# Attention softmax division split into column quarters spread over four score tiles, with the PSUM ring banks assigned by a simulated free list

A Trainium2 kernel in raw Bass, reviewed for correctness before it was run.

## The reference

~~~python
import numpy as np
import jax
import jax.numpy as jnp
def _softmax(x, axis=-1):
    return jax.nn.softmax(x, axis=axis)
def _gelu(x):
    return jax.nn.gelu(x, approximate=True)
def _silu(x):
    return jax.nn.silu(x)
def _sigmoid(x):
    return jax.nn.sigmoid(x)
def _layernorm(x, axis=-1, eps=1e-05):
    m = jnp.mean(x, axis=axis, keepdims=True)
    v = jnp.var(x, axis=axis, keepdims=True)
    return (x - m) / jnp.sqrt(v + eps)
def _scatter_add(tgt, idx, src, axis=0):
    return tgt.at[idx].add(src)
def _segment_sum(src, seg, n):
    return jax.ops.segment_sum(src, seg, n)
kernel_name = 'mk_prb_d1_jaxref_r4_80b870'
def setup_inputs(seed: int=0):
    np.random.seed(seed)
    _w = jnp.asarray
    def _L0_attn_setup():
        import jax, jax.numpy as jnp
        import numpy as np
        HEADS = 32
        key = jax.random.key(seed)
        ks = jax.random.split(key, 5)
        H = 1024
        B, S = (2, 512)
        w_scale = 1.0 / np.sqrt(H)
        return {'x': jax.random.normal(ks[0], (B, S, H), dtype=jnp.float32), 'attn_qkvw': jax.random.normal(ks[1], (H, 3 * H), dtype=jnp.float32) * w_scale, 'attn_qkvb': jax.random.normal(ks[2], (3 * H,), dtype=jnp.float32) * 0.02, 'attn_ow': jax.random.normal(ks[3], (H, H), dtype=jnp.float32) * w_scale, 'attn_ob': jax.random.normal(ks[4], (H,), dtype=jnp.float32) * 0.02}
    _L0_attn_in = _L0_attn_setup()
    def _L0_ffn_setup():
        import jax, jax.numpy as jnp
        import numpy as np
        IN_F = 1024
        OUT_F = 1024
        RANK = 8
        NUM_EXPERTS = 64
        TOP_K = 16
        ROUTER_DIM = 16
        ALPHA = 32
        SCALING = ALPHA / TOP_K
        BOTTLENECK = NUM_EXPERTS * RANK
        key = jax.random.key(seed)
        ks = jax.random.split(key, 5)
        x = jax.random.normal(ks[0], (4, 1024, IN_F), dtype=jnp.float32)
        bound_a = float(np.sqrt(6.0 / IN_F))
        A_w = jax.random.uniform(ks[1], (BOTTLENECK, IN_F), jnp.float32, -bound_a, bound_a)
        B_w = jax.random.normal(ks[2], (OUT_F, BOTTLENECK), dtype=jnp.float32) * 0.02
        Wq_w = jax.random.normal(ks[3], (ROUTER_DIM, IN_F), dtype=jnp.float32) * 0.02
        keys = jax.random.normal(ks[4], (NUM_EXPERTS, ROUTER_DIM), dtype=jnp.float32) * 0.01
        return {'x': x, 'A_w': A_w, 'B_w': B_w, 'Wq_w': Wq_w, 'keys': keys}
    _L0_ffn_in = _L0_ffn_setup()
    _d = {'L0_attn_x': _L0_attn_in['x'], 'L0_attn_attn_qkvw': _L0_attn_in['attn_qkvw'], 'L0_attn_attn_qkvb': _L0_attn_in['attn_qkvb'], 'L0_attn_attn_ow': _L0_attn_in['attn_ow'], 'L0_attn_attn_ob': _L0_attn_in['attn_ob'], 'L0_ffn_A_w': _L0_ffn_in['A_w'], 'L0_ffn_B_w': _L0_ffn_in['B_w'], 'L0_ffn_Wq_w': _L0_ffn_in['Wq_w'], 'L0_ffn_keys': _L0_ffn_in['keys']}
    _x0 = _d['L0_attn_x']
    _d['L0_attn_x'] = jax.random.normal(jax.random.fold_in(jax.random.key(seed), 1), (1, 2048, 1024), dtype=_x0.dtype)
    del _x0
    return _d
def reference(L0_attn_x, L0_attn_attn_qkvw, L0_attn_attn_qkvb, L0_attn_attn_ow, L0_attn_attn_ob, L0_ffn_A_w, L0_ffn_B_w, L0_ffn_Wq_w, L0_ffn_keys):
    def _L0_attn_ref(x, attn_qkvw, attn_qkvb, attn_ow, attn_ob):
        import jax, jax.numpy as jnp
        import numpy as np
        HEADS = 32
        B, S, H = x.shape
        hd = H // HEADS
        scale = 1.0 / np.sqrt(hd)
        qkv = x @ attn_qkvw + attn_qkvb
        qkv = qkv.reshape(B, S, 3, HEADS, hd)
        q = jnp.transpose(qkv[:, :, 0], (0, 2, 1, 3))
        k = jnp.transpose(qkv[:, :, 1], (0, 2, 1, 3))
        v = jnp.transpose(qkv[:, :, 2], (0, 2, 1, 3))
        scores = jnp.einsum('bhqd,bhkd->bhqk', q, k) * scale
        probs = jax.nn.softmax(scores, axis=-1)
        ctx = jnp.einsum('bhqk,bhkd->bhqd', probs, v)
        ctx = jnp.transpose(ctx, (0, 2, 1, 3)).reshape(B, S, H)
        return ctx @ attn_ow + attn_ob
    def _L0_ffn_ref(x, A_w, B_w, Wq_w, keys):
        import jax, jax.numpy as jnp
        import numpy as np
        IN_F = 1024
        OUT_F = 1024
        RANK = 8
        NUM_EXPERTS = 64
        TOP_K = 16
        ROUTER_DIM = 16
        ALPHA = 32
        SCALING = ALPHA / TOP_K
        BOTTLENECK = NUM_EXPERTS * RANK
        q = jnp.einsum('bsd,rd->bsr', x, Wq_w)
        scores = jnp.einsum('bsr,er->bse', q, keys)
        top_vals, top_idx = jax.lax.top_k(scores, TOP_K)
        top_w = jax.nn.softmax(top_vals, axis=-1)
        gate = jnp.sum(jax.nn.one_hot(top_idx, NUM_EXPERTS, dtype=top_w.dtype) * top_w[..., None], axis=-2)
        z = jnp.einsum('bsd,nd->bsn', x, A_w)
        z = z.reshape(*z.shape[:-1], NUM_EXPERTS, RANK)
        z_gated = (z * gate[..., None]).reshape(*z.shape[:-2], BOTTLENECK)
        out = jnp.einsum('bsn,on->bso', z_gated, B_w) * SCALING
        return out
    x = L0_attn_x
    xn = _layernorm(x, axis=-1)
    x = x + _L0_attn_ref(xn, L0_attn_attn_qkvw, L0_attn_attn_qkvb, L0_attn_attn_ow, L0_attn_attn_ob) + _L0_ffn_ref(xn, L0_ffn_A_w, L0_ffn_B_w, L0_ffn_Wq_w, L0_ffn_keys)
    return x
_drawn_inputs = setup_inputs
def setup_inputs(seed=0):
    import zlib
    import numpy as np
    out = dict(_drawn_inputs(seed))
    spreads = {}
    factors = {'L0_attn_attn_qkvb': 2.833, 'L0_attn_attn_ob': 2.885}
    for name, (base, spread) in spreads.items():
        noise = np.random.default_rng([zlib.crc32(name.encode()), seed]).standard_normal(out[name].shape)
        drawn = base * np.exp(spread * noise) if base else spread * noise
        out[name] = jnp.asarray(drawn.astype(out[name].dtype))
    for name, factor in factors.items():
        out[name] = (out[name] * factor).astype(out[name].dtype)
    return out
~~~

## The kernel before

This version passed the check below.

Parts that the change does not touch are left out, as marked.

~~~python
from contextlib import ExitStack
import concourse.bass as bass
from concourse import mybir
F32 = mybir.dt.float32
F32R = mybir.dt.float32r
ALU = mybir.AluOpType
ACT = mybir.ActivationFunctionType
AX_X = mybir.AxisListType.X
P = 128
T = 2048
D = 1024
HEADS = 32
HD = D // HEADS
SCALE = HD ** -0.5
EPS = 1e-5
KT = D // P
TT = T // P
NQ = 512
QB = T // NQ
CHUNK = NQ // P
EXPERTS = 64
RANK = 8
BOTTLENECK = EXPERTS * RANK
ROUTER = 16
SCALING = 2.0
LOWEST = -3.0e38
ROUTER_BLOCK = 0
QK_BLOCKS = 2 * D // P
Z_BLOCKS = BOTTLENECK // P
Z0 = 1 + QK_BLOCKS
BLOCKS = Z0 + Z_BLOCKS
WROW = KT * P + 1
WSLOT = (KT * P // HD + 1) * HD
V_TILES = 8
V_GROUPS = (D // NQ) * (TT // V_TILES)
V_STEPS = V_GROUPS * KT
V_SLOTS = 4
PACK = 3 * HD
BASE_TILE = 0
CHAIN_TILES = [3, 6, 9, 12, 14]
POOL_TILES = [1, 2, 4, 5, 7, 8, 10, 11, 13, 15]
POOL_ORDER = [2, 3, 4, 5, 6, 7, 8, 9, 10, 11, 12, 13, 15, 14]
LAST_CHAIN_TILES = [3, 6, 9]
LAST_POOL_TILES = [1, 2, 4, 5, 7, 8, 10]
LAST_POOL_ORDER = [2, 3, 4, 5, 6, 7, 8, 9, 10]
LAST_ONES_TILES = [11, 12, 13, 14, 15]
LAST = HEADS - 1
SLOTS = 3
RING = 8
LEAD = 4
TRANSPOSED_AT = TT - LEAD + 1
WIDE_FROM = (HEADS - 2, TT - LEAD)
MERGED_AFTER = 2
SUMS_AT = 8
OUT_KT = KT + Z_BLOCKS
READY_KT = OUT_KT - 1
FIRST_KT = 4
EARLY = 6
def wait(eng, sem, value):
    if isinstance(value, int) and value <= 0:
        return
    eng.wait_ge(sem, value)
def project_inputs(nc, x, wcat, wv, vb, keys_t, qk_scr, v_scr, gate_scr, cz_scr, ehi, qk0, part_max0):
    with ExitStack() as ctx:
        def sb(name, shape, dt=F32):
            return ctx.enter_context(nc.sbuf_tensor(name, shape, dt))
        def sem(name):
            return ctx.enter_context(nc.semaphore(name))
        xhi = sb("xhi", [P, KT, T], F32R)
        xlo = sb("xlo", [P, KT, T], F32R)
# ... lines 71 to 74 left out
        stage = sb("stage", [P, 2 * T])
        ident = sb("ident", [P, P])
        keys = sb("keys", [ROUTER, EXPERTS])
        vbias = sb("vbias", [P, D])
# ... lines 79 to 85 left out
        ps = ctx.enter_context(nc.psum_tensor("ps_a", [P, 8, NQ], F32))
# ... lines 87 to 154 left out
        QK_STORED = 32 * QK_BLOCKS // 2
        V_STORED = 16 * V_GROUPS
# ... lines 157 to 169 left out
        def _(sp):
# ... lines 171 to 177 left out
            def store_qk(blk, u):
                row = (blk - 1) * P
                for part, ev in ((0, ehi), (1, elo)):
                    sp.dma_start(qk_scr[part, bass.ds(row, P), :], ev[:, u, :]).then_inc(stored[u], 16)
            for t in range(CHUNK):
                sp.dma_start(x_in[:, t, :], x[t * P:(t + 1) * P, :]).then_inc(x_loaded[t], 16)
# ... lines 184 to 250 left out
            sp.wait_ge(neg0_ready, 1)
            sp.dma_start(qp0[PACK:PACK + 1, :].bitcast(F32), neg_max0[:, :]).then_inc(negmax0_loaded, 16)
            sp.wait_ge(negmax0_loaded, 16)
            for u in range(2):
                sp.wait_ge(stored[u], QK_STORED + V_STORED + 32 * Z_BLOCKS // 2)
        @block.gpsimd
        def _(pool):
            pool.memset(ident[:, :], 0.0).then_inc(ident_done, 1)
            pool.wait_ge(ident_done, 1)
            pool.affine_select(out=ident[:, :], in_=ident[:, :], compare_op=ALU.not_equal, fill=1.0,
# ... lines 261 to 276 left out
            pool.wait_ge(stored[1], QK_STORED)
            pool.memset(kp0[PACK:PACK + 1, :].bitcast(F32), 1.0).then_inc(ones0_done, 1)
            pool.wait_ge(ones0_done, 1)
        @block.tensor
        def _(pe):
            pe.wait_ge(ident_done, 2)
            def transpose_x(c, half):
                for t in (2 * half, 2 * half + 1):
                    n = CHUNK * c + t
                    pe.wait_ge(xn_ready, n + 1)
                    wait(pe, xlo_done, n - 1)
                    for k in range(KT):
                        last = pe.transpose(ps[:, 4 + 2 * (t % 2) + k // 4, (k % 4) * P:(k % 4 + 1) * P],
# ... lines 290 to 301 left out
            def qk_block(u, blk):
                pe.wait_ge(wlo_done, blk + 1)
                for nb in range(QB):
                    wait(pe, lo_done, quarter(blk - 1, nb))
                    project((u + 1) % 2, nb)
            def first_block(blk, c):
# ... lines 308 to 353 left out
            def maximum0(t, b):
                n = QB * t + b
                if n == 0:
                    pe.wait_ge(kq0_loaded, 16 * 6)
                    pe.wait_ge(v_taken, V_TILES * V_GROUPS)
                wait(pe, max0_free, n - 3)
                pe.matmul(ps[:, bank0(t, b), :], qp0[0:PACK, t * P:(t + 1) * P], kp0[0:PACK, b * NQ:(b + 1) * NQ],
                          start=True, stop=True).then_inc(max0_ready, 1)
            for z in range(Z_BLOCKS):
                blk = Z0 + z
# ... lines 364 to 381 left out
            pe.wait_ge(max0_free, QB * TT)
            pe.transpose(ps[0:TT, 4, 0:P], row_max0[:, :], ident[:, :]).then_inc(flip0_ready, 1)
        @block.scalar
        def _(act):
            def round_w(blk, slot, loads):
                act.wait_ge(w_loaded[slot], 16 * loads)
                wait(act, mm_ready, product(blk - 2, 3) if not isinstance(blk, int) or blk >= 2 else 0)
                act.activation(whi[:, slot, :], wraw[:, slot, 0:KT * P], ACT.Copy).then_inc(whi_done, 1)
            def deviation(c, half):
                for t in (2 * half, 2 * half + 1):
# ... lines 392 to 414 left out
            def round_v(n):
# ... lines 416 to 418 left out
                else:
                    act.wait_ge(v_ready, v_step(n - V_SLOTS))
                act.activation(v_slot(whi, n), v_slot(wraw, n), ACT.Copy).then_inc(vhi_done, 1)
            for u, blk in pair(0):
                for nb in range(QB):
# ... lines 424 to 452 left out
        def _(dve):
            def normalise(c, half):
                for t in (2 * half, 2 * half + 1):
                    n = CHUNK * c + t
# ... lines 457 to 463 left out
                    dve.wait_ge(mean_done, n + 1)
                    dve.tensor_scalar(mv[:, t, 1:2], mv[:, t, 1:2], EPS, None, ALU.add).then_inc(var_ready, 1)
                for t in (2 * half, 2 * half + 1):
                    n = CHUNK * c + t
                    dve.wait_ge(std_ready, n + 1)
                    dve.reciprocal(std[:, t, 1:2], std[:, t, 0:1]).then_inc(rstd_done, 1)
                    dve.wait_ge(rstd_done, n + 1)
                    wait(dve, xt_ready, n - CHUNK + 1)
                    dve.tensor_scalar(xn[:, t, :], x_in[:, t, :], mv[:, t, 0:1], std[:, t, 1:2],
                                      ALU.subtract, ALU.mult).then_inc(xn_ready, 1)
            def rest_x(c, half):
                for t in (2 * half, 2 * half + 1):
# ... lines 476 to 504 left out
            def done(ins):
                steps[0] += 1
                ins.then_inc(top_step, 1)
            def before():
                dve.wait_ge(top_step, steps[0])
            dve.wait_ge(score_ready, 1)
# ... lines 511 to 555 left out
            for b in range(Z_BLOCKS):
# ... lines 557 to 559 left out
                for nb in range(QB):
                    for t, n in maxima0(QB * b + nb):
                        dve.wait_ge(max0_ready, QB * t + n + 1)
                        dve.tensor_reduce(part_max0[:, t, n:n + 1], ps[:, bank0(t, n), :], AX_X, ALU.max) \
                            .then_inc(max0_free, 1)
                    if (b, nb) == (Z_BLOCKS - 1, QB - 1):
                        dve.wait_ge(max0_free, QB * TT)
                        dve.tensor_reduce(row_max0[:, :], part_max0[:, :, :], AX_X, ALU.max).then_inc(rowmax0_ready, 1)
                    c = slice(nb * NQ, (nb + 1) * NQ)
                    dve.wait_ge(mm_ready, quarter(blk, nb))
                    dve.tensor_tensor(elo[:, u, c], ps[:, nb, :], gates[:, u, c], ALU.mult).then_inc(lo_done, 1)
            dve.wait_ge(flip0_ready, 1)
            dve.tensor_scalar(neg_max0[:, :].bitcast(F32R), ps[0:TT, 4, 0:P], -1.0, None, ALU.mult) \
                .then_inc(neg0_ready, 1)
def attend(nc, qk_scr, v_scr, recip_scr, cz_scr, w2, w_early, early_loaded, qk0, part_max0, craw, ready_loaded, tail):
    with ExitStack() as ctx:
        def sb(name, shape, dt=F32):
            return ctx.enter_context(nc.sbuf_tensor(name, shape, dt))
        def sem(name):
            return ctx.enter_context(nc.semaphore(name))
        kp = [qk0[:, 1, :]] + [sb(f"kp{s}", [P, T], F32R) for s in range(1, SLOTS)]
        qp = [qk0[:, 0, :]] + [sb(f"qp{s}", [P, T], F32R) for s in range(1, SLOTS)]
        vh = [sb(f"vh{s}", [P, TT, HD]) for s in range(SLOTS)]
        probs = [sb(f"probs{s}", [P, T]) for s in range(RING)]
        psum_p = [sb(f"psum_p{s}", [P, T]) for s in range(2)]
        psum_q = [sb(f"psum_q{s}", [P, T]) for s in range(2)]
        raw_last, sums_b, recip_b, sums_q, recip_q, last_spread = tail
        raw_ctx = [raw_last if s == LAST % 3 else sb(f"raw_ctx{s}", [P, NQ]) for s in range(3)]
        out_ctx = [sb(f"out_ctx{s}", [P, NQ]) for s in range(2)]
        part_max = [part_max0, sb("part_max1", [P, TT, QB])]
        row_max = [sb(f"row_max{s}", [P, TT]) for s in range(2)]
        neg_max = [sb(f"neg_max{s}", [TT, P]) for s in range(2)]
        ones = sb("ones", [P, HD])
        ident = sb("ident_b", [P, P])
        ps = ctx.enter_context(nc.psum_tensor("ps_b", [P, 8, NQ], F32))
        ST_BANKS, RING_BANKS = 3, 4
        RING_BANK, PV_BANK = 3, 7
# ... lines 597 to 606 left out
        chained = [sem("chained0"), sem("chained1")]
        mx_ready = sem("mx_ready")
        mx_free = sem("mx_free")
        rowmax_ready = sem("rowmax_ready")
        neg_ready = sem("neg_ready")
        raw_done = sem("raw_done")
        sum_ready = sem("sum_ready")
        sums_taken = sem("sums_taken")
        recip_done = sem("recip_done")
        ctx_ready = sem("ctx_ready")
        ctx_stored = [sem("ctx_stored0"), sem("ctx_stored1")]
        def loads(h):
            return h // SLOTS + (1 if h % SLOTS else 0)
        def maxima_at(h, t):
            if h == 0:
                first, count = (6 * (t - 1), 6) if t < 6 else (30 + 5 * (t - 6), 5)
                return [(1 + n // 64, n // QB % TT, n % QB) for n in range(first, first + count)] if t else []
            hn, tn = (h + 1, t + LEAD) if t + LEAD < TT else (h + 2, t + LEAD - TT)
            return [(hn, tn, b) for b in range(QB)] if hn < HEADS else []
        ring_order = []
        for h in range(HEADS):
            for t in range(TT):
                ring_order += [("max", *u) for u in maxima_at(h, t)]
                if t == SUMS_AT and h >= 1:
                    ring_order.append(("sum", h - 1, 0, 0))
                if t == TRANSPOSED_AT and h < LAST:
                    ring_order.append(("flip", h + 1, 0, 0))
        ring_order.append(("sum", LAST, 0, 0))
        ring_place = {u: n for n, u in enumerate(ring_order)}
        maxima_until, ready_until = [0], [0]
        for u in ring_order:
            maxima_until.append(maxima_until[-1] + (u[0] == "max"))
            ready_until.append(ready_until[-1] + (u[0] != "sum"))
        def ring_bank(u):
            if u == ("sum", LAST, 0, 0):
                u = ("sum", LAST - 1, 0, 0)
            return RING_BANK + ring_place[u] % RING_BANKS
        all_maxima = maxima_until[-1]
        unused = [RING_BANK + (ring_place["sum", LAST - 1, 0, 0] + i) % RING_BANKS for i in (1, 2)]
        first_wide = 4 * TT * WIDE_FROM[0] + 4 * WIDE_FROM[1]
        wide = [(first_wide + i) % ST_BANKS for i in range(ST_BANKS)] + unused
        def st_bank(n):
            if n < first_wide:
                return n % ST_BANKS
            return wide[(n - first_wide) % len(wide)]
        before_in_bank, last_in_bank = [], {}
        for n in range(4 * TT * HEADS):
            before_in_bank.append(last_in_bank.get(st_bank(n)))
            last_in_bank[st_bank(n)] = n
        def ready_count(u):
            return ready_until[ring_place[u] + 1]
        def wait_ring(eng, u):
            if u == ("sum", LAST, 0, 0):
                eng.wait_ge(ctx_ready, LAST)
                return
            n = ring_place[u] - RING_BANKS
            if n < 0:
                return
            kind, h = ring_order[n][:2]
            if kind == "max":
                eng.wait_ge(mx_free, maxima_until[n + 1])
            elif kind == "sum":
                eng.wait_ge(ctx_ready, h + 1)
            else:
                eng.wait_ge(neg_ready, h)
        def pool_tiles(h):
            return LAST_POOL_TILES if h == LAST else POOL_TILES
        def pool_adds(h):
            return (len(POOL_TILES) - 1) * h
        def pool_count(h, t):
            return pool_adds(h) + max(1, pool_tiles(h).index(t))
        def chain_tiles(h):
            return LAST_CHAIN_TILES if h == LAST else CHAIN_TILES
        def chain_count(h, t):
            return 16 * ((len(CHAIN_TILES) + 1) * (h // 2) + chain_tiles(h).index(t) + 1)
        def merged_count(h):
            return 16 * (len(CHAIN_TILES) + 1) * (h // 2 + 1)
        def based(h, t):
            return t == BASE_TILE
        def slot(h, t):
            return ((TT - 1) * h + t - 1) % RING
        def tile(h, t):
            return psum_q[h % 2] if based(h, t) else probs[slot(h, t)]
        previous = {}
        held = {}
        for h in range(HEADS):
            for t in range(TT):
                if not based(h, t):
                    previous[h, t] = held.get(slot(h, t))
                    held[slot(h, t)] = (h, t)
        block = ctx.enter_context(nc.Block())
        @block.sync
        def _(sp):
            def load_keys(h):
                s, row = h % SLOTS, h * HD + D
                for r, hl in enumerate((0, 1, 0)):
                    sp.dma_start(kp[s][r * HD:(r + 1) * HD, :].bitcast(F32), qk_scr[hl, row:row + HD, :]) \
                        .then_inc(kq_loaded[s], 16)
            def load_queries(h):
                s, row = h % SLOTS, h * HD
                for r, hl in enumerate((0, 0, 1)):
                    sp.dma_start(qp[s][r * HD:(r + 1) * HD, :].bitcast(F32), qk_scr[hl, row:row + HD, :]) \
                        .then_inc(kq_loaded[s], 16)
            def load_values(h):
                s = h % SLOTS
                sp.dma_start(vh[s][:, :, :], v_scr[h, :, :, :]) \
                    .then_inc(v_loaded[s], 16)
            def load_negmax(h):
                s = h % SLOTS
                sp.wait_ge(neg_ready, h)
                sp.dma_start(qp[s][PACK:PACK + 1, :].bitcast(F32), neg_max[h % 2][:, :]).then_inc(negmax_loaded[s], 16)
            def store_ctx(h):
                for b in range(QB):
                    sp.wait_ge(ctx_ready, h + 1)
                    sp.dma_start(cz_scr[BOTTLENECK + h * HD:BOTTLENECK + (h + 1) * HD, b * NQ:(b + 1) * NQ],
                                 out_ctx[h % 2][b * HD:(b + 1) * HD, :]).then_inc(ctx_stored[h % 2], 16)
            def load_ready_rows():
                for s in range(2):
                    sp.wait_ge(ctx_stored[s], 16 * QB * (4 * (READY_KT - Z_BLOCKS) // 2))
                for u in range(2):
                    sp.dma_start(craw[:, u, 0:READY_KT, :],
                                 cz_scr[0:READY_KT * P, u * P:(u + 1) * P].rearrange("(k p) t -> p k t", p=P)) \
                        .then_inc(ready_loaded[u], 16)
            load_keys(1)
            load_queries(1)
            load_values(0)
            load_values(1)
            load_keys(2)
            load_queries(2)
# ... lines 736 to 738 left out
            for h in range(HEADS):
                if h >= 1:
                    sp.wait_ge(pv_done, TT * h)
                    if h + 2 < HEADS:
                        load_keys(h + 2)
                    if h == LAST:
                        load_ready_rows()
                    if h + 2 < HEADS:
# ... lines 747 to 750 left out
                    store_ctx(h - 1)
                if h < LAST:
                    load_negmax(h + 1)
            for s in range(2):
                sp.wait_ge(ctx_stored[s], 16 * QB * (HEADS // 2 - (LAST % 2 == s)))
            sp.wait_ge(sums_taken, 1)
            for b in range(QB):
                sp.dma_start(sums_q[b * HD:(b + 1) * HD, :], sums_b[b * HD:b * HD + 1, :]).then_inc(last_spread, 16)
        @block.gpsimd
        def _(pool):
            pool.memset(ident[:, :], 0.0).then_inc(ident_done, 1)
            pool.wait_ge(ident_done, 1)
            pool.affine_select(out=ident[:, :], in_=ident[:, :], compare_op=ALU.not_equal, fill=1.0,
                               base=0, pattern=[[-1, P]], channel_multiplier=1).then_inc(ident_done, 1)
            pool.memset(ones[:, :], 1.0).then_inc(ones_done, 1)
            for s in range(1, SLOTS):
                pool.wait_ge(ones_done, s)
                pool.memset(kp[s][PACK:PACK + 1, :].bitcast(F32), 1.0).then_inc(ones_done, 1)
            pool.wait_ge(ones_done, SLOTS)
            def add(h, t):
                n = pool_tiles(h).index(t)
                acc = psum_p[h % 2]
                if n == 1:
                    wait(pool, sum_ready, h - 1)
                else:
                    pool.wait_ge(pool_done, pool_adds(h) + n - 1)
                pool.wait_ge(exp_done, 64 * h + 4 * t + 4)
                first = acc if n > 1 else tile(h, pool_tiles(h)[0])
                pool.tensor_tensor(acc[:, :], first[:, :], tile(h, t)[:, :], ALU.add).then_inc(pool_done, 1)
            def chain(h, t):
                if t == chain_tiles(h)[0]:
                    pool.wait_ge(pv_done, TT * h + BASE_TILE + 1)
                wait(pool, chained[h % 2], chain_count(h, t) - 16)
                pool.wait_ge(exp_done, 64 * h + 4 * t + 4)
                pool.sem_inc(cleared, 1)
                pool.dma_start(psum_q[h % 2][:, :], tile(h, t)[:, :], accum_op=ALU.add) \
                    .then_inc(chained[h % 2], 16)
            def merge(h):
                pool.wait_ge(pool_done, pool_count(h, POOL_TILES[-1]))
                pool.wait_ge(chained[h % 2], merged_count(h) - 16)
                pool.sem_inc(cleared, 1)
                pool.dma_start(psum_q[h % 2][:, :], psum_p[h % 2][:, :], accum_op=ALU.add) \
                    .then_inc(chained[h % 2], 16)
            for h in range(HEADS):
                for t in LAST_POOL_ORDER if h == LAST else POOL_ORDER:
                    if t in chain_tiles(h):
                        chain(h, t)
                    else:
                        add(h, t)
                    if t == MERGED_AFTER and h >= 1:
                        merge(h - 1)
        @block.tensor
        def _(pe):
            def scores_t(h, t, b):
                n = 64 * h + 4 * t + b
                s = h % SLOTS
                if before_in_bank[n] is not None:
                    pe.wait_ge(exp_done, before_in_bank[n] + 1)
                elif n >= ST_BANKS:
                    pe.wait_ge(mx_free, all_maxima)
                pe.matmul(ps[:, st_bank(n), :], kp[s][0:PACK + 1, t * P:(t + 1) * P],
                          qp[s][0:PACK + 1, b * NQ:(b + 1) * NQ], start=True, stop=True).then_inc(st_ready, 1)
            def scores(hn, tn, b):
                s = hn % SLOTS
                u = ("max", hn, tn, b)
                wait_ring(pe, u)
                if tn == 0 and b == 0:
                    pe.wait_ge(kq_loaded[s], 16 * 6 * loads(hn))
                pe.matmul(ps[:, ring_bank(u), :], qp[s][0:PACK, tn * P:(tn + 1) * P],
                          kp[s][0:PACK, b * NQ:(b + 1) * NQ], start=True, stop=True).then_inc(mx_ready, 1)
            def transpose_max(h):
                u = ("flip", h, 0, 0)
                if h == 1:
                    pe.wait_ge(ident_done, 2)
                pe.wait_ge(rowmax_ready, h)
                wait_ring(pe, u)
                pe.transpose(ps[0:TT, ring_bank(u), 0:P], row_max[h % 2][:, :], ident[:, :]).then_inc(mx_ready, 1)
            def values(h, t):
                pe.wait_ge(exp_done, 64 * h + 4 * t + 4)
                if t == 0:
                    pe.wait_ge(v_loaded[h % SLOTS], 16 * (h // SLOTS + 1))
                    wait(pe, raw_done, h)
                for b in range(QB):
                    last = pe.matmul(ps[b * HD:(b + 1) * HD, PV_BANK, :], vh[h % SLOTS][:, t, :],
                                     tile(h, t)[:, b * NQ:(b + 1) * NQ], start=(t == 0), stop=(t == TT - 1))
                last.then_inc(pv_done, 1)
            def sum_of(bank, data, start, stop):
                for b in range(QB):
                    last = pe.matmul(ps[b * HD:(b + 1) * HD, bank, :], ones[:, :], data[:, b * NQ:(b + 1) * NQ],
                                     start=start, stop=stop)
                return last
            def sums(h):
                u = ("sum", h, 0, 0)
                wait_ring(pe, u)
                pe.wait_ge(chained[h % 2], merged_count(h))
                sum_of(ring_bank(u), psum_q[h % 2], True, True).then_inc(sum_ready, 1)
            def last_sums(t):
                u = ("sum", LAST, 0, 0)
                if t == LAST_ONES_TILES[0]:
                    wait_ring(pe, u)
                if t in LAST_ONES_TILES:
                    sum_of(ring_bank(u), tile(LAST, t), t == LAST_ONES_TILES[0], False)
            def step(h, t):
                ahead = maxima_at(h, t)
                for b in range(QB):
                    scores_t(h, t, b)
                    for u in ahead[b:b + 1]:
                        scores(*u)
                for u in ahead[QB:]:
                    scores(*u)
                if t == 0 and h >= 1:
                    values(h - 1, TT - 2)
                    values(h - 1, TT - 1)
                if t % 2 == 0 and t >= 2:
                    values(h, t - 2)
                    values(h, t - 1)
                    if h == LAST:
                        last_sums(t - 2)
                        last_sums(t - 1)
                if t == SUMS_AT and h >= 1:
                    sums(h - 1)
            for h in range(HEADS):
                if h >= 1:
                    pe.wait_ge(ones_done, SLOTS)
                    pe.wait_ge(negmax_loaded[h % SLOTS], 16 * loads(h))
                for t in range(TT):
                    step(h, t)
                    if t == TRANSPOSED_AT and h < LAST:
                        transpose_max(h + 1)
            values(LAST, TT - 2)
            values(LAST, TT - 1)
            last_sums(TT - 2)
            last_sums(TT - 1)
            bank = ring_bank(("sum", LAST, 0, 0))
            pe.wait_ge(chained[LAST % 2], chain_count(LAST, LAST_CHAIN_TILES[-1]))
            sum_of(bank, psum_q[LAST % 2], False, False)
            pe.wait_ge(pool_done, pool_count(LAST, LAST_POOL_TILES[-1]))
            sum_of(bank, psum_p[LAST % 2], False, True).then_inc(sum_ready, 1)
        @block.scalar
        def _(act):
            def take_raw(h):
                act.wait_ge(pv_done, TT * (h + 1))
                wait(act, ctx_ready, h - 2)
                act.activation(raw_ctx[h % 3][:, :], ps[:, PV_BANK, :], ACT.Copy).then_inc(raw_done, 1)
            def take_sums(h):
                act.wait_ge(sum_ready, h + 1)
                act.activation(sums_b[:, :], ps[:, ring_bank(("sum", h, 0, 0)), :], ACT.Copy).then_inc(sums_taken, 1)
            def wait_tile(h, t):
                if based(h, t):
                    wait(act, sum_ready, h - 1)
                    return
                if previous[h, t] is None:
                    return
                hp, tp = previous[h, t]
                act.wait_ge(pv_done, TT * hp + tp + 1)
                if tp in chain_tiles(hp):
                    act.wait_ge(chained[hp % 2], chain_count(hp, tp))
                elif tp in pool_tiles(hp):
                    act.wait_ge(pool_done, pool_count(hp, tp))
            for h in range(HEADS):
                for t in range(TT):
                    wait_tile(h, t)
                    for b in range(QB):
                        n = 64 * h + 4 * t + b
                        act.wait_ge(st_ready, n + 1)
                        act.activation(tile(h, t)[:, b * NQ:(b + 1) * NQ], ps[:, st_bank(n), :],
                                       ACT.Exp, scale=SCALE).then_inc(exp_done, 1)
                    if t == 0 and h >= 1:
                        take_raw(h - 1)
            take_raw(LAST)
            take_sums(LAST)
        @block.vector
        def _(dve):
            def take_max(hn, tn, b):
                u = ("max", hn, tn, b)
                dve.wait_ge(mx_ready, ready_count(u))
                dve.tensor_reduce(part_max[hn % 2][:, tn, b:b + 1], ps[:, ring_bank(u), :], AX_X, ALU.max) \
                    .then_inc(mx_free, 1)
            def take_transposed(h):
                u = ("flip", h, 0, 0)
                if h >= 3:
                    dve.wait_ge(negmax_loaded[(h - 2) % SLOTS], 16 * loads(h - 2))
                dve.wait_ge(mx_ready, ready_count(u))
                dve.tensor_scalar(neg_max[h % 2][:, :].bitcast(F32R), ps[0:TT, ring_bank(u), 0:P], -1.0, None,
                                  ALU.mult).then_inc(neg_ready, 1)
            def divide(h):
                bank = ps[:, ring_bank(("sum", h, 0, 0)), :]
                dve.wait_ge(sum_ready, h + 1)
                dve.reciprocal(bank, bank).then_inc(recip_done, 1)
                dve.wait_ge(raw_done, h + 1)
                wait(dve, ctx_stored[h % 2], 16 * QB * (h // 2))
                dve.wait_ge(recip_done, h + 1)
                dve.tensor_tensor(out_ctx[h % 2][:, :], raw_ctx[h % 3][:, :], bank, ALU.mult).then_inc(ctx_ready, 1)
            def row_maxima(h):
                dve.wait_ge(mx_free, 64 * h)
                dve.tensor_reduce(row_max[h % 2][:, :], part_max[h % 2][:, :, :], AX_X, ALU.max) \
                    .then_inc(rowmax_ready, 1)
            for h in range(HEADS):
                for t in range(TT):
                    for u in maxima_at(h, t):
                        take_max(*u)
                    if t == SUMS_AT and h >= 1:
                        divide(h - 1)
                    if (h + 1, TT - 1, QB - 1) in maxima_at(h, t):
                        row_maxima(h + 1)
                    if t == TRANSPOSED_AT and h < LAST:
                        take_transposed(h + 1)
def project_output(nc, x, w2, bias, cz_scr, w_early, early_loaded, ehi, recip_scr, craw, ready_loaded, tail, out):
    with ExitStack() as ctx:
        def sb(name, shape, dt=F32):
            return ctx.enter_context(nc.sbuf_tensor(name, shape, dt))
        def sem(name):
            return ctx.enter_context(nc.semaphore(name))
        whi = sb("w2hi", [P, OUT_KT, D], F32R)
        wlo = sb("w2lo", [P, OUT_KT, D], F32R)
        w_late = sb("w2_late", [P, OUT_KT - EARLY, D])
        raw_last, sums_b, recip_b, sums_q, recip_q, last_spread = tail
        chi = sb("chi", [P, 2, OUT_KT, P], F32R)
        clo = sb("clo", [P, 2, OUT_KT, P], F32R)
        xt, res = (ehi[:, i, :].rearrange("p (u d) -> p u d", u=2) for i in range(2))
        ob = sb("ob", [P, D])
        ps = ctx.enter_context(nc.psum_tensor("ps_c", [P, 8, NQ], F32))
# ... lines 973 to 989 left out
        PIECES = {0: [(0, FIRST_KT), (FIRST_KT, READY_KT), (READY_KT, OUT_KT)], 1: [(0, READY_KT), (READY_KT, OUT_KT)]}
        chi_part = sem("chi_part")
        clo_part = sem("clo_part")
        def piece_done(u, piece, part, whole):
            if piece == len(PIECES[u]) - 1:
                return whole, u + 1
            return part, sum(len(PIECES[v]) - 1 for v in range(u)) + piece + 1
        def raw_w(k):
            return w_early[:, k, :] if k < EARLY else w_late[:, k - EARLY, :]
        block = ctx.enter_context(nc.Block())
        @block.sync
        def _(sp):
# ... lines 1002 to 1020 left out
            for b in range(QB):
                sp.dma_start(cz_scr[BOTTLENECK + LAST * HD:BOTTLENECK + HEADS * HD, b * NQ:(b + 1) * NQ],
                             sums_b[b * HD:(b + 1) * HD, :]).then_inc(last_stored, 16)
            sp.wait_ge(last_stored, 16 * QB)
            for u in range(2):
# ... lines 1026 to 1044 left out
        def _(pool):
            pool.wait_ge(last_recip_loaded, 16 * QB)
            pool.tensor_tensor(sums_b[:, :], raw_last[:, :], recip_b[:, :], ALU.mult).then_inc(last_ready, 1)
            pool.wait_ge(last_ready, 1)
            pool.wait_ge(ob_loaded, 16)
# ... lines 1050 to 1054 left out
        def _(pe):
            def tile(i, u, first=False):
                if not first:
                    pe.wait_ge(chi_done, 2 * i + u + 1)
                    pe.wait_ge(clo_done, 2 * i + u + 1)
                wait(pe, res_ready, 2 * i + u - 1)
                n = 0
                for k in range(OUT_KT):
# ... lines 1063 to 1082 left out
        def _(act):
            def split(i, u):
                act.wait_ge(c_loaded[u], 16 * (i + 1))
                wait(act, mm_ready, 2 * i + u - 1)
                act.activation(chi[:, u, :, :], craw[:, u, :, :], ACT.Copy).then_inc(chi_done, 1)
            def split_piece(u, piece):
                k0, k1 = PIECES[u][piece]
# ... lines 1090 to 1092 left out
            def split_w(k):
                act.wait_ge(early_loaded if k < EARLY else w_loaded[k - EARLY], 16)
                act.activation(whi[:, k, :], raw_w(k), ACT.Copy).then_inc(whi_done, 1)
            split_piece(0, 0)
            split_w(0)
# ... lines 1098 to 1108 left out
        def _(dve):
# ... lines 1110 to 1122 left out
            def finish(i, u):
                dve.wait_ge(mm_ready, 2 * i + u + 1)
                dve.wait_ge(xb_done, 2 * i + u + 1)
                wait(dve, out_stored[u], 16 * i)
                dve.tensor_tensor(res[:, u, :], ps[:, 2 * u:2 * u + 2, :].rearrange("p b n -> p (b n)"),
                                  xt[:, u, :], ALU.add).then_inc(res_ready, 1)
            split_piece(0, 0)
            split_w(0)
            dve.wait_ge(last_spread, 16 * QB)
            dve.reciprocal(recip_q[:, :], sums_q[:, :]).then_inc(last_recip, 1)
            split_w(1)
            split_piece(0, 1)
# ... lines 1135 to 1148 left out
def build(nc, x, wcat, wv, vb, keys_t, w2, bias, out):
    qk_scr = nc.dram_tensor("qk_scr", [2, 2 * D, T], F32, kind="Internal").ap()
    v_scr = nc.dram_tensor("v_scr", [HEADS, P, TT, HD], F32, kind="Internal").ap()
    gate_scr = nc.dram_tensor("gate_scr", [EXPERTS, T], F32, kind="Internal").ap()
    recip_scr = nc.dram_tensor("recip_scr", [T], F32, kind="Internal").ap()
    cz_scr = nc.dram_tensor("cz_scr", [D + BOTTLENECK, T], F32, kind="Internal").ap()
    with ExitStack() as ctx:
        with nc.sbuf_tensor("ehi", [P, 2, T], F32) as ehi:
            pass
        qk0 = ctx.enter_context(nc.sbuf_tensor("qk0", [P, 2, T], F32R))
        part_max0 = ctx.enter_context(nc.sbuf_tensor("part_max0", [P, TT, QB], F32))
        project_inputs(nc, x, wcat, wv, vb, keys_t, qk_scr, v_scr, gate_scr, cz_scr, ehi, qk0, part_max0)
        w_early = ctx.enter_context(nc.sbuf_tensor("w2_early", [P, EARLY, D], F32))
        early_loaded = ctx.enter_context(nc.semaphore("early_loaded"))
        craw = ctx.enter_context(nc.sbuf_tensor("craw", [P, 2, OUT_KT, P], F32))
        ready_loaded = [ctx.enter_context(nc.semaphore(f"ready_loaded{u}")) for u in range(2)]
        tail = [ctx.enter_context(nc.sbuf_tensor(n, [P, w], F32))
                for n, w in (("raw_last", NQ), ("sums_b", NQ), ("recip_b", NQ), ("sums_q", T // P), ("recip_q", T // P))]
        tail.append(ctx.enter_context(nc.semaphore("last_spread")))
        attend(nc, qk_scr, v_scr, recip_scr, cz_scr, w2, w_early, early_loaded, qk0, part_max0, craw, ready_loaded, tail)
        project_output(nc, x, w2, bias, cz_scr, w_early, early_loaded, ehi, recip_scr, craw, ready_loaded, tail, out)
def kernel(**inputs):
# ... lines 1171 to 1192 left out
    aps = [nc.dram_tensor(n, a.shape, F32, kind="ExternalInput").ap() for n, a in arrays.items()]
    out = nc.dram_tensor("out", [T, D], F32, kind="ExternalOutput").ap()
# ... lines 1195 to 1198 left out
~~~

## The change

The division of a head's context by its softmax sums was one long reciprocal and one long multiply on VectorE, which stalled the row-maximum reductions behind it. The change cuts both into four 128-column parts and slots them between the maxima of tiles 9 to 12. The PSUM bank holding the sums is now kept out of the four-bank ring until the last part is done, and bank numbers and previous occupants come from a first-in-first-out list built in Python. `ctx_ready` and `recip_done` therefore count four per head, and their waits are scaled by `QB`.

~~~diff
--- before.py
+++ after.py
@@ -51,8 +51,10 @@
 TRANSPOSED_AT = TT - LEAD + 1
 WIDE_FROM = (HEADS - 2, TT - LEAD)
 MERGED_AFTER = 2
 SUMS_AT = 8
+DIVIDE_AT = SUMS_AT + 1
+GIVEN_BACK_AT = DIVIDE_AT + QB - 1
 OUT_KT = KT + Z_BLOCKS
 READY_KT = OUT_KT - 1
 FIRST_KT = 4
 EARLY = 6
@@ -628,22 +630,30 @@
             for t in range(TT):
                 ring_order += [("max", *u) for u in maxima_at(h, t)]
                 if t == SUMS_AT and h >= 1:
                     ring_order.append(("sum", h - 1, 0, 0))
+                if t == GIVEN_BACK_AT and h >= 1:
+                    ring_order.append(("given back", h - 1, 0, 0))
                 if t == TRANSPOSED_AT and h < LAST:
                     ring_order.append(("flip", h + 1, 0, 0))
-        ring_order.append(("sum", LAST, 0, 0))
-        ring_place = {u: n for n, u in enumerate(ring_order)}
-        maxima_until, ready_until = [0], [0]
+        ring_bank, ring_before, maxima_until, ready_until = {}, {}, {}, {}
+        idle = [(RING_BANK + n, None) for n in range(RING_BANKS)]
+        maxima, ready = 0, 0
         for u in ring_order:
-            maxima_until.append(maxima_until[-1] + (u[0] == "max"))
-            ready_until.append(ready_until[-1] + (u[0] != "sum"))
-        def ring_bank(u):
-            if u == ("sum", LAST, 0, 0):
-                u = ("sum", LAST - 1, 0, 0)
-            return RING_BANK + ring_place[u] % RING_BANKS
-        all_maxima = maxima_until[-1]
-        unused = [RING_BANK + (ring_place["sum", LAST - 1, 0, 0] + i) % RING_BANKS for i in (1, 2)]
+            if u[0] == "given back":
+                u = ("sum", *u[1:])
+                idle.append((ring_bank[u], u))
+                continue
+            ring_bank[u], ring_before[u] = idle.pop(0)
+            maxima += u[0] == "max"
+            ready += u[0] != "sum"
+            maxima_until[u], ready_until[u] = maxima, ready
+            if u[0] != "sum":
+                idle.append((ring_bank[u], u))
+        ring_bank["sum", LAST, 0, 0] = ring_bank["sum", LAST - 1, 0, 0]
+        all_maxima = maxima
+        unused = [RING_BANK + n for n in range(RING_BANKS)
+                  if RING_BANK + n not in (ring_bank["sum", LAST, 0, 0], ring_bank["flip", LAST, 0, 0])]
         first_wide = 4 * TT * WIDE_FROM[0] + 4 * WIDE_FROM[1]
         wide = [(first_wide + i) % ST_BANKS for i in range(ST_BANKS)] + unused
         def st_bank(n):
             if n < first_wide:
@@ -653,21 +663,18 @@
         for n in range(4 * TT * HEADS):
             before_in_bank.append(last_in_bank.get(st_bank(n)))
             last_in_bank[st_bank(n)] = n
         def ready_count(u):
-            return ready_until[ring_place[u] + 1]
+            return ready_until[u]
         def wait_ring(eng, u):
-            if u == ("sum", LAST, 0, 0):
-                eng.wait_ge(ctx_ready, LAST)
+            before = ring_before.get(u, ("sum", LAST - 1))
+            if before is None:
                 return
-            n = ring_place[u] - RING_BANKS
-            if n < 0:
-                return
-            kind, h = ring_order[n][:2]
+            kind, h = before[:2]
             if kind == "max":
-                eng.wait_ge(mx_free, maxima_until[n + 1])
+                eng.wait_ge(mx_free, maxima_until[before])
             elif kind == "sum":
-                eng.wait_ge(ctx_ready, h + 1)
+                eng.wait_ge(ctx_ready, QB * (h + 1))
             else:
                 eng.wait_ge(neg_ready, h)
         def pool_tiles(h):
             return LAST_POOL_TILES if h == LAST else POOL_TILES
@@ -716,9 +723,9 @@
                 sp.wait_ge(neg_ready, h)
                 sp.dma_start(qp[s][PACK:PACK + 1, :].bitcast(F32), neg_max[h % 2][:, :]).then_inc(negmax_loaded[s], 16)
             def store_ctx(h):
                 for b in range(QB):
-                    sp.wait_ge(ctx_ready, h + 1)
+                    sp.wait_ge(ctx_ready, QB * (h + 1))
                     sp.dma_start(cz_scr[BOTTLENECK + h * HD:BOTTLENECK + (h + 1) * HD, b * NQ:(b + 1) * NQ],
                                  out_ctx[h % 2][b * HD:(b + 1) * HD, :]).then_inc(ctx_stored[h % 2], 16)
             def load_ready_rows():
                 for s in range(2):
@@ -815,17 +822,17 @@
                 u = ("max", hn, tn, b)
                 wait_ring(pe, u)
                 if tn == 0 and b == 0:
                     pe.wait_ge(kq_loaded[s], 16 * 6 * loads(hn))
-                pe.matmul(ps[:, ring_bank(u), :], qp[s][0:PACK, tn * P:(tn + 1) * P],
+                pe.matmul(ps[:, ring_bank[u], :], qp[s][0:PACK, tn * P:(tn + 1) * P],
                           kp[s][0:PACK, b * NQ:(b + 1) * NQ], start=True, stop=True).then_inc(mx_ready, 1)
             def transpose_max(h):
                 u = ("flip", h, 0, 0)
                 if h == 1:
                     pe.wait_ge(ident_done, 2)
                 pe.wait_ge(rowmax_ready, h)
                 wait_ring(pe, u)
-                pe.transpose(ps[0:TT, ring_bank(u), 0:P], row_max[h % 2][:, :], ident[:, :]).then_inc(mx_ready, 1)
+                pe.transpose(ps[0:TT, ring_bank[u], 0:P], row_max[h % 2][:, :], ident[:, :]).then_inc(mx_ready, 1)
             def values(h, t):
                 pe.wait_ge(exp_done, 64 * h + 4 * t + 4)
                 if t == 0:
                     pe.wait_ge(v_loaded[h % SLOTS], 16 * (h // SLOTS + 1))
@@ -842,15 +849,15 @@
             def sums(h):
                 u = ("sum", h, 0, 0)
                 wait_ring(pe, u)
                 pe.wait_ge(chained[h % 2], merged_count(h))
-                sum_of(ring_bank(u), psum_q[h % 2], True, True).then_inc(sum_ready, 1)
+                sum_of(ring_bank[u], psum_q[h % 2], True, True).then_inc(sum_ready, 1)
             def last_sums(t):
                 u = ("sum", LAST, 0, 0)
                 if t == LAST_ONES_TILES[0]:
                     wait_ring(pe, u)
                 if t in LAST_ONES_TILES:
-                    sum_of(ring_bank(u), tile(LAST, t), t == LAST_ONES_TILES[0], False)
+                    sum_of(ring_bank[u], tile(LAST, t), t == LAST_ONES_TILES[0], False)
             def step(h, t):
                 ahead = maxima_at(h, t)
                 for b in range(QB):
                     scores_t(h, t, b)
@@ -880,22 +887,22 @@
             values(LAST, TT - 2)
             values(LAST, TT - 1)
             last_sums(TT - 2)
             last_sums(TT - 1)
-            bank = ring_bank(("sum", LAST, 0, 0))
+            bank = ring_bank[("sum", LAST, 0, 0)]
             pe.wait_ge(chained[LAST % 2], chain_count(LAST, LAST_CHAIN_TILES[-1]))
             sum_of(bank, psum_q[LAST % 2], False, False)
             pe.wait_ge(pool_done, pool_count(LAST, LAST_POOL_TILES[-1]))
             sum_of(bank, psum_p[LAST % 2], False, True).then_inc(sum_ready, 1)
         @block.scalar
         def _(act):
             def take_raw(h):
                 act.wait_ge(pv_done, TT * (h + 1))
-                wait(act, ctx_ready, h - 2)
+                wait(act, ctx_ready, QB * (h - 2))
                 act.activation(raw_ctx[h % 3][:, :], ps[:, PV_BANK, :], ACT.Copy).then_inc(raw_done, 1)
             def take_sums(h):
                 act.wait_ge(sum_ready, h + 1)
-                act.activation(sums_b[:, :], ps[:, ring_bank(("sum", h, 0, 0)), :], ACT.Copy).then_inc(sums_taken, 1)
+                act.activation(sums_b[:, :], ps[:, ring_bank[("sum", h, 0, 0)], :], ACT.Copy).then_inc(sums_taken, 1)
             def wait_tile(h, t):
                 if based(h, t):
                     wait(act, sum_ready, h - 1)
                     return
@@ -923,35 +930,45 @@
         def _(dve):
             def take_max(hn, tn, b):
                 u = ("max", hn, tn, b)
                 dve.wait_ge(mx_ready, ready_count(u))
-                dve.tensor_reduce(part_max[hn % 2][:, tn, b:b + 1], ps[:, ring_bank(u), :], AX_X, ALU.max) \
+                dve.tensor_reduce(part_max[hn % 2][:, tn, b:b + 1], ps[:, ring_bank[u], :], AX_X, ALU.max) \
                     .then_inc(mx_free, 1)
             def take_transposed(h):
                 u = ("flip", h, 0, 0)
                 if h >= 3:
                     dve.wait_ge(negmax_loaded[(h - 2) % SLOTS], 16 * loads(h - 2))
                 dve.wait_ge(mx_ready, ready_count(u))
-                dve.tensor_scalar(neg_max[h % 2][:, :].bitcast(F32R), ps[0:TT, ring_bank(u), 0:P], -1.0, None,
+                dve.tensor_scalar(neg_max[h % 2][:, :].bitcast(F32R), ps[0:TT, ring_bank[u], 0:P], -1.0, None,
                                   ALU.mult).then_inc(neg_ready, 1)
-            def divide(h):
-                bank = ps[:, ring_bank(("sum", h, 0, 0)), :]
-                dve.wait_ge(sum_ready, h + 1)
+            def reciprocal(h, part):
+                bank = ps[:, ring_bank["sum", h, 0, 0], part * P:(part + 1) * P]
+                if part == 0:
+                    dve.wait_ge(sum_ready, h + 1)
                 dve.reciprocal(bank, bank).then_inc(recip_done, 1)
-                dve.wait_ge(raw_done, h + 1)
-                wait(dve, ctx_stored[h % 2], 16 * QB * (h // 2))
-                dve.wait_ge(recip_done, h + 1)
-                dve.tensor_tensor(out_ctx[h % 2][:, :], raw_ctx[h % 3][:, :], bank, ALU.mult).then_inc(ctx_ready, 1)
+            def normalise(h, part):
+                c = slice(part * P, (part + 1) * P)
+                dve.wait_ge(recip_done, QB * h + part + 1)
+                if part == 0:
+                    dve.wait_ge(raw_done, h + 1)
+                    wait(dve, ctx_stored[h % 2], 16 * QB * (h // 2))
+                dve.tensor_tensor(out_ctx[h % 2][:, c], raw_ctx[h % 3][:, c], ps[:, ring_bank["sum", h, 0, 0], c],
+                                  ALU.mult).then_inc(ctx_ready, 1)
             def row_maxima(h):
                 dve.wait_ge(mx_free, 64 * h)
                 dve.tensor_reduce(row_max[h % 2][:, :], part_max[h % 2][:, :, :], AX_X, ALU.max) \
                     .then_inc(rowmax_ready, 1)
             for h in range(HEADS):
                 for t in range(TT):
-                    for u in maxima_at(h, t):
-                        take_max(*u)
-                    if t == SUMS_AT and h >= 1:
-                        divide(h - 1)
+                    ahead = maxima_at(h, t)
+                    for b in range(max(QB, len(ahead))):
+                        for u in ahead[b:b + 1]:
+                            take_max(*u)
+                        if h >= 1 and 0 <= t - DIVIDE_AT < QB:
+                            if b == 1:
+                                reciprocal(h - 1, t - DIVIDE_AT)
+                            if b == 3:
+                                normalise(h - 1, t - DIVIDE_AT)
                     if (h + 1, TT - 1, QB - 1) in maxima_at(h, t):
                         row_maxima(h + 1)
                     if t == TRANSPOSED_AT and h < LAST:
                         take_transposed(h + 1)
~~~

## The check

The check is the build for the chip, then a run in the instruction-level simulator with its race detector on. The run must end, and the outputs must be finite and agree with the reference within bounds. The ways it can end:

A. it passes
B. a data race: two accesses to the same memory (SBUF, PSUM or DRAM) that nothing orders, a PSUM bank conflict among them
C. a semaphore race: a wait that different increments can meet, or an increment or clear that is not ordered with a wait and can change what the wait sees
D. deadlock or hang: instructions wait on each other for ever, whether the build finds the cycle, the simulator stops, or the run times out
E. NaN or inf turns up in an output or on the way
F. wrong values: finite, but they differ from the reference by more than the check allows
G. a read of memory that was never written or still holds another tile's data, or an access out of bounds
H. the build refuses the kernel: no space, an operand or instruction that the hardware rules do not allow, or a check of the builder such as low-precision accumulation
I. the chip stops the program with an error

## The review, before the run

**Counts.** `recip_done` and `ctx_ready` rise four per head. `normalise` waits for `QB * h + part + 1`, `store_ctx` for `QB * (h + 1)`, and `take_raw` for `QB * (h - 2)`, which covers the multiply of head h-3 on the same `raw_ctx` slot. `maxima_until[u]` and `ready_until[u]` include u, as the old `[n + 1]` forms did. All correct.

**Ring order against PE and DVE order.** PE issues the maxima of step (h, 8), then `sums(h - 1)`, then the maxima of tiles 9 to 12 on three banks. The given-back bank joins the tail, so in an ordinary head the fourth maximum of tile 13 takes it. That maximum waits for `ctx_ready` at `QB * (h + 1)` of the summed head. DVE issues that head's last `normalise` before any maximum of tile 13, so there is no cycle. A bank last held by a flip is guarded by `neg_ready`. Safe.

**Sync queue.** `store_ctx(h - 1)` now waits until tile 12, and `load_negmax(h + 1)` follows at tile 13. PE needs the latter only at head h+1. Safe.

**Last head.** `ahead` is empty, but `range(max(QB, len(ahead)))` still runs all parts. `("sum", LAST)` reuses the bank of sum 30, and `wait_ring` waits for `ctx_ready` at `QB * LAST`. Safe.

**Banks lent to the wide score rotation: least trust.** From (30, 12), `st_bank` also rotates through `unused`, the ring banks that hold neither the last sum nor the last flip. Their first use has no earlier score, so the only guard is `elif n >= ST_BANKS: pe.wait_ge(mx_free, all_maxima)`. That suffices only if the last reader of each such bank was a maximum or came before the last maximum's reduction on VectorE. In the old round robin both were the last two maxima's banks.

The new list, with numbers:
- Head 0 makes 80 maxima and one flip, leaving idle [4, 5, 6, 3].
- Each of heads 1 to 29 maps [a, b, c, d] to [d, b, a, c], with period 3. Head 30 starts at [6, 5, 3, 4].
- 36 maxima leave that order, and sum 29 takes bank 6.
- Tiles 9 to 11 make 12 maxima on [5, 3, 4], returning to the same order. Tile 12 has none, because `hn` is 32.
- Giving back yields [5, 3, 4, 6]. Flip 31 takes bank 5, and sum 30 takes bank 3.
- `unused` is [4, 6]. Bank 4 last held a maximum, but bank 6 last held sum 29.

`first_wide` is 1968, so `wide` is [0, 1, 2, 4, 6]. Bank 6 is first written by `scores_t(30, 13, 0)`, which waits only for `mx_free >= 1984`.

DVE raises `mx_free` to 1984 in `take_max(31, 15, 3)`, at (30, 11), b = 3. After that instruction it still issues `normalise(29, 2)`, then `reciprocal(29, 3)` and `normalise(29, 3)`. All three touch bank 6: columns 256–383 are read, and columns 384–511 are read and rewritten in place. The PE matmul overwrites all 512 columns on 128 partitions.

**Whether another edge orders it.** On PE before that matmul, the `values` waits depend on `exp_done`. ACT's chain leads to `pv_done`, `chained`, `pool_done` and `sum_ready`, and its `take_raw(29)` asks for `ctx_ready` at only `QB * 27`. Flip 31 comes after step (30, 13). The path through `store_ctx(29)` and `negmax_loaded` reaches PE only at head 31. No edge carries `ctx_ready` at 120 to PE in time.

The pair is unordered, and it is also a PE write against DVE accesses in one bank and quadrant, which the Trainium skill's PSUM page describes as a collision. If the write came first, head 29 would also be divided wrongly. A wait for `ctx_ready >= QB * (LAST - 1)` on the first use would close it.

**Numerics and shapes.** The column slices tile 512 exactly, and the in-place fp32 reciprocal is unchanged arithmetic. All visible `ring_bank(...)` calls became lookups.

Chances: A 8%, B 85%, C 1%, D 2%, E 0.5%, F 2%, G 0.5%, H 0.5%, I 0.5%.

Forecast: B.

## The result

The version failed with a data race.

~~~text
PsumBankConflict: PSUM bank conflict (core 0): PE WRITE(ps_b) and the earlier DVE WRITE(ps_b) both use PSUM bank 6, partitions 0-31, and nothing orders them: the earlier instruction is DVE instruction #2651 and engine PE is only synchronized with DVE instructions through #2648. Two engines may not access one 2048-byte PSUM bank within the same 32-partition quadrant at the same time, reads included and whether or not their bytes overlap (here partitions 0-127 on DVE and 0-127 on PE): the bank is one single-ported RAM per partition and the hardware does not arbitrate. On trn2 the NEFF runs to completion and NRT reports TRAINIUM_NC_ERROR_TYPE_PSUM_COLLISION (NRT_EXEC_COMPLETED_WITH_ERR, code 1004), a colliding read can return corrupted data and a colliding Activation or DVE write is mostly dropped; measured for every pairing of a PE write, an Activation read or write and a DVE read or write in one block, clean across quadrants and across banks. Order the two with a semaphore wait, or put them on different banks. (neuron-cc's scheduler fences such pairs, in a pass concourse does not run; Tile serializes the accesses to each PSUM bank.)
Prior Instruction I-26486 : DVE Reciprocal out=[dt.float32@ps_b_set+3456:[[4096, 128], [1, 128]]] in=[dt.float32@ps_b_set+3456:[[4096, 128], [1, 128]]]  update:S[recip_done]++1
Current Instruction I-16459 :  PE Matmult wait:S[mx_free]>=1984 out=[dt.float32@ps_b_set+3072:[[4096, 128], [1, 512]]] in=[dt.float32r@qk0_set:[[4096, 97], [1, 512]], dt.float32r@qk0_set+3712:[[4096, 97], [1, 128]]] start_tensor_calc=True stop_tensor_calc=True tile_size=(128, 128) tile_position=(0, 0)  update:S[st_ready]++1
~~~

## The repair

A later version passed the same check. Against the failing version:

~~~diff
--- before.py
+++ after.py
@@ -809,18 +809,19 @@
         @block.tensor
         def _(pe):
             def scores_t(h, t, b):
                 n = 64 * h + 4 * t + b
                 s = h % SLOTS
                 if before_in_bank[n] is not None:
                     pe.wait_ge(exp_done, before_in_bank[n] + 1)
                 elif n >= ST_BANKS:
                     pe.wait_ge(mx_free, all_maxima)
+                    pe.wait_ge(ctx_ready, QB * (LAST - 1))
                 pe.matmul(ps[:, st_bank(n), :], kp[s][0:PACK + 1, t * P:(t + 1) * P],
                           qp[s][0:PACK + 1, b * NQ:(b + 1) * NQ], start=True, stop=True).then_inc(st_ready, 1)
             def scores(hn, tn, b):
                 s = hn % SLOTS
                 u = ("max", hn, tn, b)
                 wait_ring(pe, u)
                 if tn == 0 and b == 0:
                     pe.wait_ge(kq_loaded[s], 16 * 6 * loads(hn))
                 pe.matmul(ps[:, ring_bank[u], :], qp[s][0:PACK, tn * P:(tn + 1) * P],
~~~

## Why

**The guard that no longer covers its bank.** From score number 1968 on, `st_bank` also rotates through two ring banks listed in `unused`. The first score in such a bank has no earlier score there. Its only guard is `elif n >= ST_BANKS: pe.wait_ge(mx_free, all_maxima)`, which by itself is enough only when every other engine's last access to the bank is the last maximum's reduction on VectorE or is ordered before it.

Before the change that held. The round robin made `unused` the banks of the last two maxima, and `divide(29)` ran whole at tile 8 of head 30, ahead of the maxima of tiles 9 to 11.

The change breaks both conditions:
- The quarters run at tiles 9 to 12, because `DIVIDE_AT = SUMS_AT + 1`.
- The sum's bank stays out of the ring until "given back" at tile 12. Head 30 has no maxima from tile 12 on, so none reuses that bank.

**The bank numbers.** The free list enters head 30 as [6, 5, 3, 4]. Thirty-six maxima preserve that order, and sum 29 takes bank 6. Flip 31 later takes bank 5 and sum 30 bank 3, so `unused` is [4, 6] and `wide` is [0, 1, 2, 4, 6]. Score 1971 takes bank 4 and score 1972 takes bank 6.

**The message, decoded.**
- The PE output starts at element 3072 = 6 × 512, which is all of bank 6.
- Its stationary operand, `qk0_set+3712`, is 2048 + 13 × 128, or key tile 13. The moving operand starts at 0, so b = 0. With head 30 in slot 0, this is `scores_t(30, 13, 0)`, n = 1972.
- The VectorE write at 3456 = 3072 + 384 covers columns 384–511, which is `reciprocal(29, 3)`.

**The order on VectorE.** `take_max(31, 15, 3)` at (30, 11) raises `mx_free` to 1984. After it come `normalise(29, 2)`, `row_maxima(31)` and `reciprocal(29, 3)`. That third position fits a PE synchronised through #2648 and a conflicting #2651. `normalise(29, 3)` follows.

**The repair.** It adds one line, `pe.wait_ge(ctx_ready, QB * (LAST - 1))`, with value 4 × 30 = 120. Only `normalise` increments `ctx_ready`, four times per head, so 120 is reached when `normalise(29, 3)` completes. That multiply itself waits for `recip_done` at 120. All eight division instructions of head 29 are therefore finished before PE writes bank 6.

This is a real ordering and a cure. It adds no cycle: everything those divisions need from PE is issued earlier in PE's program, and the repaired version passed. The wait also falls on score 1971 in bank 4, which does not need it.

**Not settled.** The tool reports one pair. By code order the two multiplies `normalise(29, 2)` and `normalise(29, 3)` are equally unordered with the matmul, but no message shows them. No run shows whether the values would have been wrong, or what the added wait costs in time.

## On a chip

Yes, it could do harm on a chip. The Trainium skill's PSUM page says a PE write and a VectorE access to one bank and quadrant at the same time raise an error, return wrong data to the reader and mostly drop the VectorE write. By the code, a matmul that landed early would also overwrite sums of head 29 not yet used, but no chip run shows how often the two would meet.

## The review in hindsight

The review was right, and the result confirms it at bank 6, `scores_t(30, 13, 0)` and `reciprocal(29, 3)`.

The deciding step was to run the free list by hand to its end, rather than stop at an ordinary head where "the fourth maximum of tile 13 takes it" behind a proper guard. That gave `unused` as [4, 6], with bank 6 last held by a sum instead of a maximum. The review then asked what VectorE still issues after the instruction that lifts `mx_free` to 1984, and found the remaining quarters. It also searched for another edge carrying `ctx_ready` at 120 to PE. The wait it proposed is the one the repair adds.

Its list of what follows that reduction leaves out `row_maxima(31)`. That instruction does not touch bank 6, so the argument is unaffected.

## What to carry to other kernels

When a change alters how banks are assigned, or moves the last reader of a bank later, recheck every place that borrows a bank under a wait on some other event. A wait on a counter does not order the instructions that the counting engine issues after that increment. Work the allocation through to the last trips, where one kind of work has run out, and write down who last held each borrowed bank. PSUM accesses by two engines must be ordered per bank and 32-partition quadrant, even when their columns differ.
